# A change to a kernel

A Trainium2 kernel in Tile. Each change is traced through the code before it is run; then its result is given, and at the end why.

## The inputs

From the reference program:

~~~python
kernel_name = 'mk_gps_d2_gnn_r16_e8e491'
~~~

The reference program's inputs, by name, type and shape:

~~~text
x: float32 [625, 512]
src: int32 [10000]
dst: int32 [10000]
edge_type_2: int32 [10000]
L0_gnn_basis1: float32 [30, 512, 512]
L0_gnn_att1: float32 [2, 30]
L0_gnn_gate_w1: float32 [2, 512, 1]
L0_gnn_root1: float32 [512, 512]
L0_gnn_bias1: float32 [512]
L0_gnn_basis2: float32 [30, 512, 512]
L0_gnn_att2: float32 [2, 30]
L0_gnn_gate_w2: float32 [2, 512, 1]
L0_gnn_root2: float32 [512, 512]
L0_gnn_bias2: float32 [512]
L0_mix_kqv_w: float32 [512, 1536]
L0_mix_kqv_b: float32 [1536]
L0_mix_proj_w: float32 [512, 512]
L0_mix_proj_b: float32 [512]
L0_mix_n1_g: float32 [512]
L0_mix_n1_b: float32 [512]
L0_mix_n2_g: float32 [512]
L0_mix_n2_b: float32 [512]
L0_mix_mlp_w1: float32 [512, 512]
L0_mix_mlp_b1: float32 [512]
L0_mix_mlp_w2: float32 [512, 512]
L0_mix_mlp_b2: float32 [512]
L0_mix_w: float32 [256, 512]
L0_ffn_router_w: float32 [64, 512]
L0_ffn_w1: float32 [128, 512]
L0_ffn_b1: float32 [128]
L0_ffn_w2: float32 [512, 128]
L0_ffn_b2: float32 [512]
L1_gnn_norm1_g: float32 [512]
L1_gnn_norm1_b: float32 [512]
L1_gnn_norm2_g: float32 [512]
L1_gnn_norm2_b: float32 [512]
L1_gnn_W_conv: float32 [512, 512]
L1_gnn_b_conv: float32 [512]
L1_gnn_Wq: float32 [512, 512]
L1_gnn_Wk: float32 [512, 512]
L1_gnn_Wv: float32 [512, 512]
L1_gnn_Wo: float32 [512, 512]
L1_gnn_proj: float32 [256, 64]
L1_mix_w_qkv: float32 [1536, 512]
L1_mix_w_proj: float32 [512, 512]
L1_mix_b_proj: float32 [512]
L1_ffn_Wg: float32 [512, 8]
L1_ffn_bg: float32 [8]
L1_ffn_W1: float32 [8, 512, 2048]
L1_ffn_b1: float32 [8, 2048]
L1_ffn_W2: float32 [8, 2048, 512]
L1_ffn_b2: float32 [8, 512]
~~~

## The kernel

This version passes the check below. Parts that the changes do not touch are left out, as marked.

~~~python
from contextlib import ExitStack
import numpy as np
import concourse.bass as bass
import concourse.tile as tile
from concourse import mybir
from concourse.bass import ds
from concourse._compat import with_exitstack
F32 = mybir.dt.float32
F32R = mybir.dt.float32r
F16 = mybir.dt.float16
BF16 = mybir.dt.bfloat16
I32 = mybir.dt.int32
U32 = mybir.dt.uint32
AF = mybir.ActivationFunctionType
OP = mybir.AluOpType
AX = mybir.AxisListType
PSUM = bass.MemoryType.PSUM
N, D = 625, 512
TP, NT = 125, 5
FC, FW = 4, 628
HALF = 314
E = 10000
EP, ET = 125, 80
NB, NR = 30, 2
CAPT = 9
NKEY = 2 * NT
NS = NKEY * CAPT
OD1, OD2 = 320, 352
BLK = 8
@with_exitstack
def gps_kernel(ctx: ExitStack, tc: tile.TileContext, I: dict, out: bass.AP, dbg=None):
    nc = tc.nc
    V, S, G, T, Q = nc.vector, nc.scalar, nc.gpsimd, nc.tensor, nc.sync
    def dump(name, ap):
        if dbg is not None:
            dbg(tc, name, ap)
    cp = ctx.enter_context(tc.tile_pool(name="cp", bufs=1))
    big = ctx.enter_context(tc.tile_pool(name="big", bufs=1))
    sm = ctx.enter_context(tc.tile_pool(name="sm", bufs=2))
    dram = ctx.enter_context(tc.tile_pool(name="dram", bufs=1, space=bass.MemoryType.DRAM))
    top = ExitStack()
    bp_ = []
    NF, NW, NBAS = 8, 8, 6
    def ftile(name, dt=F32):
        return big.tile([128, 2576], dt, tag="F", name=name, bufs=NF)
    def fm(t):
        return t[:, : FC * FW].rearrange("p (c n) -> p c n", c=FC)
    def tm(t):
        return t[:TP, : NT * D].rearrange("p (t d) -> p t d", t=NT)
    def wtile(name, dt=F32):
        return big.tile([128, 2048], dt, tag="W", name=name, bufs=NW)
    def w4(t):
        return t.rearrange("p (c o) -> p c o", c=FC)
    def f32(ap):
        return ap.bitcast(F32)
    jp = cp.tile([128, 128], I32, name="jp")
    G.iota(jp, pattern=[[1, 128]], base=0, channel_multiplier=-1)
    ident = cp.tile([128, 128], F32, name="ident")
    V.tensor_scalar(ident, jp, 0.0, None, op0=OP.is_equal)
    tri = cp.tile([128, 128], BF16, name="tri")
    V.tensor_scalar(tri, jp, 0.0, None, op0=OP.is_gt)
    onesb = cp.tile([128, 128], BF16, name="onesb")
    V.memset(onesb, 1.0)
    ones_r = cp.tile([128, 128], F32R, name="ones_r")
    V.memset(f32(ones_r), 1.0)
    eps5, eps3 = 1e-5, 1e-3
    def colbias(name, n=FC):
        t = cp.tile([128, n], F32, name="c_" + name)
        Q.dma_start(t, I[name])
        return t
    def rowbias(name, tag="rb", src=None, bufs=1):
        a = I[name] if src is None else src
        t = sm.tile([128, D], F32, name="r_" + name, tag=tag, bufs=bufs)
        Q.dma_start(t[:TP], bass.AP(tensor=a.tensor, offset=a.offset, ap=[[0, TP], [1, D]]))
        return t[:TP]
    def split_w(raw, name, lo_eng=None):
        hi = wtile(name + "_hi", F32R)
        lo = wtile(name + "_lo", F32R)
        S.copy(hi, raw)
        (lo_eng or G).tensor_tensor(lo, raw, f32(hi), op=OP.subtract)
        return w4(hi), w4(lo)
    def load_w(src, name, scale=None, lo_eng=None):
        raw = wtile(name + "_raw")
        Q.dma_start(w4(raw), src.rearrange("(c p) o -> p c o", p=128))
        if scale is None:
            return split_w(raw, name, lo_eng)
        hi = wtile(name + "_hi", F32R)
        lo = wtile(name + "_lo", F32R)
        for c in range(FC):
            S.activation(w4(hi)[:, c], w4(raw)[:, c], AF.Copy, scale=scale[:, c : c + 1])
            V.scalar_tensor_tensor(w4(lo)[:, c], w4(raw)[:, c], scale[:, c : c + 1],
                                   f32(w4(hi)[:, c]), op0=OP.mult, op1=OP.subtract)
        return w4(hi), w4(lo)
    def rsqrt(var, eps, p, n):
        r = sm.tile([p, 4, n], F32, name="rsq", tag="rsq")
        ve, vh, y, t = (r[:, k] for k in range(4))
        V.tensor_scalar_add(ve, var, eps)
        V.tensor_single_scalar(t.bitcast(I32), ve.bitcast(I32), 1, op=OP.arith_shift_right)
        V.tensor_scalar(y.bitcast(I32), t.bitcast(I32), -1.0, float(0x5F3759DF), op0=OP.mult, op1=OP.add)
        V.tensor_scalar_mul(vh, ve, -0.5)
        for _ in range(3):
            V.tensor_tensor(t, y, y, op=OP.mult)
            V.tensor_tensor(t, t, vh, op=OP.mult)
            V.scalar_tensor_tensor(y, t, 1.5, y, op0=OP.add, op1=OP.mult)
        return y
    def layernorm(src, eps, dst):
        mv = sm.tile([TP, NT, 2], F32, name="ln_mv", tag="ln_mv")
        for t in range(NT):
            st = sm.tile([TP, 6], F32, name="ln_st", tag="ln_st")
            V.bn_stats(st, src[:, t])
            V.bn_aggr(mv[:, t], st)
        rs = rsqrt(mv[:, :, 1], eps, TP, NT)
        for t in range(NT):
            V.tensor_scalar(dst[:, t], src[:, t], mv[:, t, 0:1], rs[:, t : t + 1],
                            op0=OP.subtract, op1=OP.mult)
    def pad(t):
        V.memset(f32(t)[:, :, N:FW], 0.0)
    L = ExitStack()
    bp_.append(top.enter_context(tc.tile_pool(name="bas", bufs=1)))
    pp = L.enter_context(tc.tile_pool(name="pp", bufs=1, space=PSUM))
    def ps2(name):
        return pp.tile([128, 2, 512], F32, tag="mm", name=name, bufs=2)
    def ps1(name):
        return pp.tile([128, 512], F32, tag="b", name=name, bufs=3)
    def to_fm(src, name, full=None, split=True):
        if split:
            hi, lo = fm(ftile(name + "_hi", F32R)), fm(ftile(name + "_lo", F32R))
            pad(hi)
            pad(lo)
        if full is not None:
            pad(full)
        for t in range(NT):
# ... lines 133 to 136 left out
            if split:
                S.copy(hi[:, :, sl], ps[:, :, :TP])
                V.tensor_tensor(lo[:, :, sl], ps[:, :, :TP], f32(hi[:, :, sl]), op=OP.subtract)
            if full is not None:
                V.tensor_copy(full[:, :, sl], ps[:, :, :TP])
        return (hi, lo) if split else None
    def mm_fm(ps, pairs, m, first=True, last=True):
        n = len(pairs)
        for i, ((wh, wl), (xh, xl)) in enumerate(pairs):
            for c in range(FC):
                wm = slice(128 * m, 128 * m + 128)
                seq = [(wh, xh), (wh, xl), (wl, xh)]
                for j, (w, x) in enumerate(seq):
                    for h in range(2):
                        T.matmul(ps[:, h, :HALF], w[:, c, wm], x[:, c, HALF * h : HALF * h + HALF],
                                 start=first and i == 0 and c == 0 and j == 0,
                                 stop=last and i == n - 1 and c == FC - 1 and j == 2)
    def mm_tm(ps, pairs, t, ncols=512):
        n = len(pairs)
        for i, ((xh, xl), (wh, wl)) in enumerate(pairs):
            for c in range(FC):
                sl = slice(TP * t, TP * t + TP)
                seq = [(xh, wh), (xh, wl), (xl, wh)]
                for j, (x, w) in enumerate(seq):
                    T.matmul(ps, x[:, c, sl], w[:, c, :ncols], start=i == 0 and c == 0 and j == 0,
                             stop=i == n - 1 and c == FC - 1 and j == 2)
    def v2(ps):
        return ps[:, :, :HALF]
    def h2(ap):
        return ap.rearrange("p (h n) -> p h n", h=2)
# ... lines 167 to 170 left out
    for nm in ("src", "dst", "edge_type_2"):
        ti = sm.tile([EP, ET], I32, name="ei_" + nm, tag="ei", bufs=1)
        Q.dma_start(ti, I[nm].rearrange("(p t) -> p t", p=EP))
        tf = cp.tile([EP, ET], F32, name="ef_" + nm)
        V.tensor_copy(tf, ti)
        edges[nm] = tf
    bias1 = colbias("L0_gnn_bias1")
    n1g, n1b = colbias("L0_mix_n1_g"), colbias("L0_mix_n1_b")
# ... lines 179 to 187 left out
    for ly in (1, 2):
        a = I[f"L0_gnn_att{ly}"]
        t = cp.tile([128, NR, NB], F32, name=f"att{ly}")
        Q.dma_start(t, bass.AP(tensor=a.tensor, offset=a.offset, ap=[[0, 128], [NB, NR], [1, NB]]))
        b = cp.tile([120, 144], F32, name=f"attbd{ly}")
        V.memset(b, 0.0)
        for r in range(NR):
            for ic in range(4):
                k = 16 + r * 64 + ic * 16
                Q.dma_start(b[ic * NB : ic * NB + NB, k : k + 1], a[r].rearrange("(b o) -> b o", o=1))
        att[ly] = (t, b)
    xn_t = ftile("xn")
    xn = tm(xn_t)
    layernorm(tm(x_sb), eps5, xn)
    dump("xn", xn)
    AT = [cp.tile([128, NT, FW], F32R, name=f"AT{r}") for r in range(NR)]
    def build_adjacency():
        base = ftile("adj")
        off = [ET * NKEY]
        def carve(p, shape, dt, at=None):
            n = -(-int(np.prod(shape)) * (4 if dt in (F32, I32) else 2) // 4)
            o = off[0] if at is None else at
            if at is None:
                off[0] += n
            t = base[:p, o : o + n]
            t = t if dt == F32 else t.bitcast(dt)
            if len(shape) == 2:
                t = t.rearrange("p (a b) -> p a b", b=shape[1])
            return t
        srcf, dstf, tyf = edges["src"], edges["dst"], edges["edge_type_2"]
        for r in range(NR):
            V.memset(f32(AT[r])[:, :, N:FW], 0.0)
        io10 = carve(128, [NKEY], F32)
        G.iota(io10, pattern=[[1, NKEY]], base=0, channel_multiplier=0,
               allow_small_or_imprecise_dtypes=True)
        ioS = carve(128, [NS], F16)
        G.iota(ioS, pattern=[[1, NS]], base=0, channel_multiplier=0,
               allow_small_or_imprecise_dtypes=True)
        io128 = carve(128, [128], F16)
        G.iota(io128, pattern=[[1, 128]], base=0, channel_multiplier=0,
               allow_small_or_imprecise_dtypes=True)
        it = carve(EP, [ET], F32)
        V.tensor_scalar(it, srcf, float(TP), None, op0=OP.is_ge)
        for k in range(2, NT):
            V.scalar_tensor_tensor(it, srcf, float(TP * k), it, op0=OP.is_ge, op1=OP.add)
        il1 = carve(EP, [ET], F32)
        V.scalar_tensor_tensor(il1, it, -float(TP), srcf, op0=OP.mult, op1=OP.add)
        V.tensor_scalar_add(il1, il1, 1.0)
        j1 = carve(EP, [ET], F32)
        V.tensor_scalar_add(j1, dstf, 1.0)
        key = carve(EP, [ET], F32)
        V.scalar_tensor_tensor(key, tyf, float(NT), it, op0=OP.mult, op1=OP.add)
        oh = carve(EP, [ET, NKEY], BF16)
        V.tensor_tensor(oh, key.rearrange("p (t o) -> p t o", o=1).broadcast_to([EP, ET, NKEY]),
                        io10[:EP].rearrange("p (o k) -> p o k", o=1).broadcast_to([EP, ET, NKEY]),
                        op=OP.is_equal)
        pt = ps1("ab_tot")
        for k in range(NKEY):
            T.matmul(pt[:ET, k : k + 1], oh[:, :, k], onesb[:EP, 0:1], start=True, stop=True)
        totb = carve(ET, [NKEY], BF16)
        V.tensor_copy(totb, pt[:ET, :NKEY])
        pv = carve(ET, [ET, NKEY], BF16)
        V.tensor_tensor(pv, tri[:ET, :ET].rearrange("p (t o) -> p t o", o=1).broadcast_to([ET, ET, NKEY]),
                        totb.rearrange("p (o k) -> p o k", o=1).broadcast_to([ET, ET, NKEY]),
                        op=OP.mult)
        rk = ps2("ab_rank")
        hw = ET * NKEY // 2
        ohf = oh.rearrange("p t k -> p (t k)")
        pvf = pv.rearrange("p t k -> p (t k)")
        for h in range(2):
            T.matmul(rk[:EP, h, :hw], tri[:EP, :EP], ohf[:, hw * h : hw * h + hw], start=True, stop=False)
            T.matmul(rk[:EP, h, :hw], onesb[:ET, :EP], pvf[:, hw * h : hw * h + hw], start=False, stop=True)
        prod = carve(EP, [ET, NKEY], F32, at=0)
        pf = prod.rearrange("p t k -> p (t k)")
        V.tensor_tensor(pf.rearrange("p (h n) -> p h n", h=2), rk[:EP, :, :hw],
                        ohf.rearrange("p (h n) -> p h n", h=2), op=OP.mult)
        pos = carve(EP, [ET], F32)
        V.tensor_reduce(pos, prod, axis=AX.X, op=OP.add)
        pc = ps1("ab_cnt")
        T.matmul(pc[:, :NKEY], onesb[:ET, :], totb, start=True, stop=True)
        cm = carve(128, [1], F32)
        V.tensor_reduce(cm, pc[:, :NKEY], axis=AX.X, op=OP.max)
        flag = cp.tile([128, 1], I32, name="flag")
        V.tensor_copy(flag, cm)
        posi = carve(EP, [ET], I32)
        V.tensor_copy(posi, pos)
        V.tensor_single_scalar(posi, posi, 7, op=OP.arith_shift_right)
        hi = carve(EP, [ET], F32)
        V.tensor_copy(hi, posi)
        slo = carve(EP, [ET], F32)
        V.scalar_tensor_tensor(slo, hi, -128.0, pos, op0=OP.mult, op1=OP.add)
        shi = carve(EP, [ET], F32)
        V.scalar_tensor_tensor(shi, key, float(CAPT), hi, op0=OP.mult, op1=OP.add)
        ioN = carve(128, [N + 1], F16, at=2 * NS)[:, :N]
        G.iota(ioN, pattern=[[1, N]], base=1, channel_multiplier=0,
               allow_small_or_imprecise_dtypes=True)
        pp_ = ps1("ab_perm")
        for t in range(ET):
            sh = sm.tile([EP, 128 + 2 * NS], F16, name="sh", tag="U", bufs=2)
            so = sh[:, :128]
            V.tensor_scalar(so, io128[:EP], slo[:, t : t + 1], None, op0=OP.is_equal)
            hh = sh[:, 128:].rearrange("p (a s) -> p a s", a=2)
            V.tensor_scalar(hh[:, 0], ioS[:EP], shi[:, t : t + 1], il1[:, t : t + 1],
                            op0=OP.is_equal, op1=OP.mult)
            V.tensor_scalar(hh[:, 1], ioS[:EP], shi[:, t : t + 1], j1[:, t : t + 1],
                            op0=OP.is_equal, op1=OP.mult)
            T.matmul(pp_[:, : 2 * NS], so, sh[:, 128:],
                     start=t == 0, stop=t == ET - 1)
        srt = carve(128, [2, NS], F32, at=0)
        S.copy(srt.rearrange("p a s -> p (a s)"), pp_[:, : 2 * NS])
        for k in range(NKEY):
            r, i = divmod(k, NT)
            pa = ps2("ab_a")
            for s in range(CAPT):
                col = k * CAPT + s
                oo = sm.tile([128, N + TP], F16, name="oo", tag="T", bufs=3)
                oi = oo[:, N:]
                V.tensor_scalar(oi, ioN[:, :TP], srt[:, 0, col : col + 1], None, op0=OP.is_equal)
                oj = oo[:, :N]
                V.tensor_scalar(oj, ioN, srt[:, 1, col : col + 1], None, op0=OP.is_equal)
                for jt in range(NT):
                    b, q = divmod(jt, 4)
                    T.matmul(pa[:TP, b, TP * q : TP * q + TP], oj[:, TP * jt : TP * jt + TP], oi,
                             start=s == 0 and q == 0, stop=s == CAPT - 1, skip_group_check=True)
            dst = AT[r][:TP, :, TP * i : TP * i + TP]
            S.copy(dst[:, :4], pa[:TP, 0, : 4 * TP].rearrange("p (q n) -> p q n", q=4))
            S.copy(dst[:, 4], pa[:TP, 1, :TP])
        return flag
    flag = build_adjacency()
    ATf = [dram.tile([NT, TP, FW], F32, name=f"ATf{r}") for r in range(NR)]
    ASf = dram.tile([NT, TP, FW], F32, name="ASf")
    ALLE = (mybir.EngineType.PE, mybir.EngineType.Activation, mybir.EngineType.DVE, mybir.EngineType.Pool, mybir.EngineType.SP)
    def crowded():
        return nc.values_load(flag[0:1, 0:1], min_val=0, max_val=E) > CAPT * 128
    def dense_adjacency():
        iof = sm.tile([128, N], F32, name="iof", tag="T", bufs=3)
        G.iota(iof, pattern=[[1, N]], base=0, channel_multiplier=0, allow_small_or_imprecise_dtypes=True)
        zero = sm.tile([128, N + TP], F16, name="zero", tag="T", bufs=3)
        V.memset(zero, 0.0)
        ecol = {k: I[k].rearrange("(p t) -> p t", p=EP) for k in ("src", "dst", "edge_type_2")}
        def count(part, row, col, r, dst):
            ps = ps2("dn")
            for h in range(2):
                T.matmul(ps[:TP, h, :HALF], zero[:EP, :TP], zero[:EP, :HALF], start=True, stop=False, skip_group_check=True)
            with tc.For_i(0, ET) as t:
                ei = sm.tile([EP, 3], I32, name="dn_i", tag="rb", bufs=1)
                for k, nm in enumerate((row, col, "edge_type_2")):
                    Q.dma_start(ei[:, k : k + 1], ecol[nm][:, ds(t, 1)])
                ef = sm.tile([EP, 4], F32, name="dn_f", tag="gate")
                V.tensor_copy(ef[:, :3], ei)
                V.tensor_scalar_add(ef[:, 0:1], ef[:, 0:1], -float(TP * part))
                V.tensor_single_scalar(ef[:, 3:4], ef[:, 2:3], float(r) if r is not None else 0.0,
                                       op=OP.is_equal if r is not None else OP.is_ge)
                oh = sm.tile([EP, FW + TP], F16, name="dn_o", tag="U", bufs=2)
                V.memset(oh, 0.0)
                V.tensor_scalar(oh[:, FW:], iof[:EP, :TP], ef[:, 0:1], None, op0=OP.is_equal)
                V.tensor_scalar(oh[:, :N], iof[:EP], ef[:, 1:2], ef[:, 3:4], op0=OP.is_equal, op1=OP.mult)
                for h in range(2):
                    T.matmul(ps[:TP, h, :HALF], oh[:, FW:], oh[:, HALF * h : HALF * h + HALF],
                             start=False, stop=False, skip_group_check=True)
            o = sm.tile([TP, FW], F32, name="dn_out", tag="T", bufs=3)
            V.tensor_copy(h2(o), ps[:TP, :, :HALF])
            Q.dma_start(dst, o)
        for part in range(NT):
            for r in range(NR):
                count(part, "dst", "src", r, ATf[r][part])
            count(part, "src", "dst", None, ASf[part])
    dump("AT0", f32(AT[0][:TP]))
    dump("AT1", f32(AT[1][:TP]))
    def mix0():
# ... lines 358 to 362 left out
        for c in range(FC):
# ... lines 364 to 367 left out
            full = sm.tile([128, N], F32, name="hfull", tag="T", bufs=3)
# ... lines 369 to 373 left out
        wT = {}
        wraw = wtile("mixw_raw")
        ww = w4(wraw)[:, :, :256]
        Q.dma_start(ww, I["L0_mix_w"].rearrange("(c p) o -> p c o", p=128))
        wt = wtile("mixw", F32R).rearrange("p (a c o) -> p a c o", a=2, c=FC)
        S.copy(wt[:, 0], ww)
        G.tensor_tensor(wt[:, 1], ww, f32(wt[:, 0]), op=OP.subtract)
        wT = (wt[:, 0], wt[:, 1])
        half_c = cp.tile([128, 2], F32, name="half_c")
        V.memset(half_c, -0.5)
        def feature_side(which, off):
            W = load_w(I["L0_mix_kqv_w"][:, 512 * off : 512 * off + 512], "kqv%d" % off)
            xh, xl = fm(ftile(which + "T_hi", F32R)), fm(ftile(which + "T_lo", F32R))
            pxd = ps1(which + "_xd")
            for m in range(FC):
# ... lines 389 to 393 left out
                sq = sm.tile([128, FW], F32, name="sq", tag="T", bufs=3)
# ... lines 395 to 398 left out
            nxd = sm.tile([TP, 2 * NT], F32, name="nxd", tag="nxd")
# ... lines 400 to 406 left out
        for t, ps, nx in feature_side("k", 0):
            e = sm.tile([TP, 256], F32, name="kpe", tag="U", bufs=2)
# ... lines 409 to 413 left out
        for t, ps, nx in feature_side("q", 1):
            e = sm.tile([TP, 256], F32, name="kpe", tag="U", bufs=2)
# ... lines 416 to 422 left out
        VW = 514
# ... lines 424 to 427 left out
        W = load_w(I["L0_mix_kqv_w"][:, 1024:1536], "kqv2")
        vb = rowbias("L0_mix_kqv_b_v")
        for t in range(NT):
            ps = ps1("v")
            mm_tm(ps[:TP], [(hT, W)], t)
            vf = sm.tile([TP, D], F32, name="vf", tag="U", bufs=2)
# ... lines 434 to 452 left out
        for t in range(NT):
# ... lines 454 to 460 left out
            den = sm.tile([TP, 1], F32, name="den", tag="den")
# ... lines 462 to 466 left out
        W = load_w(I["L0_mix_proj_w"], "proj")
# ... lines 468 to 480 left out
        for c in range(FC):
# ... lines 482 to 485 left out
            full = sm.tile([128, N], F32, name="hfull", tag="T", bufs=3)
# ... lines 487 to 491 left out
        W = load_w(I["L0_mix_mlp_w1"], "mlp1")
        gT = (fm(ftile("gT_hi", F32R)), fm(ftile("gT_lo", F32R)))
        for m in range(FC):
            ps = ps2("mlp1")
            mm_fm(ps, [(W, yT)], m)
            full = sm.tile([128, FW], F32, name="gfull", tag="T", bufs=3)
# ... lines 498 to 500 left out
        W = load_w(I["L0_mix_mlp_w2"], "mlp2")
        b2 = rowbias("L0_mix_mlp_b2")
        for t in range(NT):
            ps = ps1("mlp2")
            mm_tm(ps[:TP], [(gT, W)], t)
            G.tensor_tensor(y2[:, t], y2[:, t], b2, op=OP.add)
            xr = sm.tile([TP, D], F32, name="xr", tag="U", bufs=2)
            Q.dma_start(xr, I["x"][TP * t : TP * t + TP])
            G.tensor_tensor(y2[:, t], y2[:, t], xr, op=OP.add)
            V.tensor_tensor(y2[:, t], y2[:, t], ps[:TP], op=OP.add)
        return y2
    xmix = mix0()
    dump("xmix", xmix)
    def relation_weights(ly, od):
        n = D - od
        at, abd = att[ly]
        raws = [w4(wtile(f"w{ly}_{r}")) for r in range(NR)]
        bd, bp = I[f"basisd{ly}"], I[f"basisp{ly}"]
        for b in range(NB):
            for hf in range(2):
                bt = bp_[0].tile([128, 2, od], F32, tag="B", name="bas", bufs=NBAS)
                Q.dma_start(bt, bd[b, hf])
                for r in range(NR):
                    o = raws[r][:, 2 * hf : 2 * hf + 2, :od]
                    if b == 0:
                        V.tensor_scalar(o, bt, at[:, r, b : b + 1], None, op0=OP.mult)
                    else:
                        V.scalar_tensor_tensor(o, bt, at[:, r, b : b + 1], o, op0=OP.mult, op1=OP.add)
        for blk in range(BLK if n else 0):
            ps = pp.tile([128, 512], F32, tag="cb", name="comb", bufs=1)
            for hf in range(4):
                bt = bp_[0].tile([120, 4, n], F32, tag="B", name="basp", bufs=NBAS)
                Q.dma_start(bt, bp[blk, hf])
                for g in range(4):
                    gg = hf * 4 + g
                    T.matmul(ps[:, :n], abd[:, 16 - gg : 144 - gg], bt[:, g], start=gg == 0, stop=gg == 15)
            for r in range(NR):
                p0 = 64 * (blk % 2)
                S.copy(raws[r][p0 : p0 + 64, blk // 2, od:], ps[64 * r : 64 * r + 64, :n])
        return raws
    def gates(gw, XT, name):
        ps = ps2(name)
        mm_fm(ps, [(gw, XT)], 0)
        gs = sm.tile([2, FW], F32, name=name + "_s", tag="T", bufs=3)
        S.activation(h2(gs), ps[:2, :, :HALF], AF.Sigmoid)
        pt = ps1(name + "_t")
        for t in range(NT):
            T.transpose(pt[:TP, 2 * t : 2 * t + 2], gs[:, TP * t : TP * t + TP], ident[:2, :2])
        g = sm.tile([TP, NT, NR], F32, name=name, tag="gate")
        V.tensor_copy(g.rearrange("p t r -> p (t r)"), pt[:TP, : NT * NR])
        return g
    gate_w = {}
    for ly in (1, 2):
        raw = sm.tile([128, FC, NR], F32, name="gwraw", tag="gwraw")
        Q.dma_start(raw, I[f"gate{ly}"])
        t = cp.tile([128, 2, FC, 2], F32R, name=f"gw{ly}")
        S.copy(t[:, 0], raw)
        V.tensor_tensor(t[:, 1], raw, f32(t[:, 0]), op=OP.subtract)
        gate_w[ly] = t
    def gate_stationary(ly):
        wt = wtile("gate", F32R)
        V.memset(f32(wt[:, :1024]), 0.0)
        v = wt[:, :1024].rearrange("p (a c o) -> p a c o", a=2, c=FC)
        for a in range(2):
            V.tensor_copy(v[:, a, :, :NR], f32(gate_w[ly][:, a]))
        return v[:, 0], v[:, 1]
    def aggregate_dense(src_d, g, r, z):
        for m in range(FC):
            ps = ps2("zd")
            for t in range(NT):
                y = sm.tile([TP, 128], F32, name="yd", tag="U", bufs=2)
                Q.dma_start(y, src_d[:, t, 128 * m : 128 * m + 128])
                V.tensor_scalar(y, y, g[:, t, r : r + 1], None, op0=OP.mult)
                a = sm.tile([TP, FW], F32, name="ad", tag="T", bufs=3)
                Q.dma_start(a, ATf[r][t])
                for h in range(2):
                    T.matmul(ps[:, h, :HALF], y, a[:, HALF * h : HALF * h + HALF], start=t == 0, stop=t == NT - 1)
            S.copy(h2(z[0][:, m]), v2(ps))
            V.tensor_tensor(h2(z[1][:, m]), v2(ps), h2(f32(z[0][:, m])), op=OP.subtract)
    def aggregate(ysrc, g, r, ly):
        yh, yl = ftile("yg_hi", F32R), ftile("yg_lo", F32R)
        yh, yl = tm(yh), tm(yl)
# ... lines 583 to 596 left out
            V.tensor_tensor(h2(zl[:, m]), v2(ps), h2(f32(zh[:, m])), op=OP.subtract)
        return zh, zl
    xm_d = dram.tile([TP, NT, D], F32, name="xm_d")
    Q.dma_start(xm_d, xmix)
    raws = relation_weights(1, OD1)
    xT = to_fm(xn, "xnT")
    g = gates(gate_stationary(1), xT, "gate1")
    xn_d = dram.tile([TP, NT, D], F32, name="xn_d")
    Q.dma_start(xn_d, xn)
    Z = [aggregate(xn, g, r, 1) for r in range(NR)]
    with tc.If(crowded()):
        dense_adjacency()
        for r in range(NR):
            aggregate_dense(xn_d, g, r, Z[r])
    Wr = [split_w(raws[r].rearrange("p c o -> p (c o)"), f"w1_{r}") for r in range(NR)]
    Wroot = load_w(I["L0_gnn_root1"], "root1")
    h1T = fm(ftile("h1T"))
    for m in range(FC):
        ps = ps2("h1")
        mm_fm(ps, [(Wroot, xT), (Wr[0], Z[0]), (Wr[1], Z[1])], m)
        S.activation(h2(h1T[:, m]), v2(ps), AF.Relu, bias=bias1[:, m : m + 1])
    raws = relation_weights(2, OD2)
    hT = (fm(ftile("h1T_hi", F32R)), fm(ftile("h1T_lo", F32R)))
    for m in range(FC):
        S.copy(hT[0][:, m], h1T[:, m])
        V.tensor_tensor(hT[1][:, m], h1T[:, m], f32(hT[0][:, m]), op=OP.subtract)
    h1 = tm(ftile("h1"))
    for t in range(NT):
        ps = ps1("h1t")
        for c in range(FC):
            T.transpose(ps[:TP, 128 * c : 128 * c + 128], h1T[:, c, TP * t : TP * t + TP], ident)
        S.copy(h1[:, t], ps[:TP])
    dump("h1", h1)
    g = gates(gate_stationary(2), hT, "gate2")
    h1_d = dram.tile([TP, NT, D], F32, name="h1_d")
    Q.dma_start(h1_d, h1)
    Z = [aggregate(h1, g, r, 2) for r in range(NR)]
    with tc.If(crowded()):
        for r in range(NR):
            aggregate_dense(h1_d, g, r, Z[r])
    Wr = [split_w(raws[r].rearrange("p c o -> p (c o)"), f"w2_{r}") for r in range(NR)]
    Wroot = load_w(I["L0_gnn_root2"], "root2")
    x1 = tm(ftile("x1"))
    Q.dma_start(x1, xm_d)
    bias2 = rowbias("L0_gnn_bias2")
    for t in range(NT):
        ps = ps1("x1")
        mm_tm(ps[:TP], [(hT, Wroot), (Z[0], Wr[0]), (Z[1], Wr[1])], t)
        G.tensor_tensor(x1[:, t], x1[:, t], bias2, op=OP.add)
        V.tensor_tensor(x1[:, t], x1[:, t], ps[:TP], op=OP.add)
    dump("x1", x1)
    def ffn0(x1):
        lx = ftile("ln2")
        layernorm(x1, eps5, tm(lx))
        xT = to_fm(tm(lx), "x1T")
        raw = wtile("f0raw")
        rw = raw[:, :1024].rearrange("p (a c o) -> p a c o", a=2, c=FC)
        for k in range(2):
            Q.dma_start(rw[:, 0, :, 64 * k : 64 * k + 64], I["L0_ffn_router_w"].rearrange("(c p) o -> p c o", p=128))
        Q.dma_start(rw[:, 1], I["L0_ffn_w1"].rearrange("(c p) o -> p c o", p=128))
        Q.dma_start(raw[:, 1024:1536], I["L0_ffn_w2"])
        hi, lo = wtile("f0hi", F32R), wtile("f0lo", F32R)
        S.copy(hi[:, :1536], raw[:, :1536])
        G.tensor_tensor(lo[:, :1536], raw[:, :1536], f32(hi[:, :1536]), op=OP.subtract)
# ... lines 661 to 663 left out
        lg = sm.tile([64, FW], F32, name="lg", tag="T", bufs=3)
# ... lines 665 to 667 left out
        full = sm.tile([128, FW], F32, name="f0full", tag="T", bufs=3)
        S.activation(h2(full), v2(ps), AF.Gelu, bias=fb1)
# ... lines 670 to 675 left out
        rb = ftile("route")
        r3 = [rb[:TP, 320 * k : 320 * k + 320].rearrange("p (t e) -> p t e", t=NT) for k in range(6)]
        pr, oh, mk, pm, io64, _ = r3
        ptv = pt[:TP, :320].rearrange("p (t e) -> p t e", t=NT)
        mx = sm.tile([TP, NT], F32, name="mx", tag="mx")
        V.tensor_reduce(mx, ptv, axis=AX.X, op=OP.max)
        V.tensor_tensor(pr, ptv, mx.rearrange("p (t o) -> p t o", o=1).broadcast_to([TP, NT, 64]), op=OP.subtract)
        S.activation(pr, pr, AF.Exp)
        V.tensor_reduce(mx, pr, axis=AX.X, op=OP.add)
        V.reciprocal(mx, mx)
        V.tensor_tensor(pr, pr, mx.rearrange("p (t o) -> p t o", o=1).broadcast_to([TP, NT, 64]), op=OP.mult)
        ix = sm.tile([TP, NT, 8], U32, name="ix", tag="ix")
        for t in range(NT):
            m8 = sm.tile([TP, 8], F32, name="m8", tag="m8")
            V.max(m8, pr[:, t])
            V.max_index(ix[:, t], m8, pr[:, t])
        ixf = sm.tile([TP, NT, 2], F32, name="ixf", tag="ixf")
        V.tensor_copy(ixf, ix[:, :, :2])
        G.iota(io64, pattern=[[0, NT], [1, 64]], base=0, channel_multiplier=0, allow_small_or_imprecise_dtypes=True)
        V.tensor_tensor(oh, io64, ixf[:, :, 0:1].broadcast_to([TP, NT, 64]), op=OP.is_equal)
        V.tensor_tensor(mk, io64, ixf[:, :, 1:2].broadcast_to([TP, NT, 64]), op=OP.is_equal)
        V.tensor_tensor(mk, mk, oh, op=OP.add)
        mb = sm.tile([TP, NT, 64], BF16, name="mb", tag="T", bufs=3)
        V.tensor_copy(mb, mk)
        V.tensor_tensor(pm, pr, mk, op=OP.mult)
# ... lines 701 to 708 left out
        gk = sm.tile([TP, NT], F32, name="gk", tag="gk")
        V.tensor_reduce(gk, pm, axis=AX.X, op=OP.add)
# ... lines 711 to 723 left out
    ex = ctx.enter_context(tc.tile_pool(name="ex", bufs=1))
    def xtile(name, dt=F32):
        return ex.tile([128, 2576], dt, tag="X", name=name, bufs=1)
    def bn_cols(src, g, name):
        mv = ex.tile([128, FC, 2], F32, name=name + "_mv", tag="bn_mv", bufs=2)
        for c in range(FC):
            st = ex.tile([128, 2, 6], F32, name="bn_st", tag="bn_st", bufs=2)
            V.bn_stats(st[:, 0], src[:, c, :512])
            V.bn_stats(st[:, 1], src[:, c, 512:N])
            V.bn_aggr(mv[:, c], st)
        y = rsqrt(mv[:, :, 1], eps5, 128, FC)
        sc = ex.tile([128, FC], F32, name=name + "_sc", tag="bn_sc", bufs=2)
        V.tensor_tensor(sc, y, g, op=OP.mult)
        return mv, sc
    def layer1(x2):
# ... lines 739 to 743 left out
        AS = AT[1]
# ... lines 745 to 751 left out
        ones_r = sm.tile([128, 128], F32R, name="ones_r", tag="U", bufs=2)
        V.memset(f32(ones_r), 1.0)
        ps = ps2("deg")
        for t in range(NT):
            for h in range(2):
                T.matmul(ps[:, h, :HALF], ones_r[:TP], AS[:TP, t, HALF * h : HALF * h + HALF],
                         start=t == 0, stop=t == NT - 1)
        rdeg = wtile("rdeg")[:, :FW]
        V.tensor_scalar_max(h2(rdeg), v2(ps), 1.0)
        V.reciprocal(rdeg, rdeg)
# ... lines 762 to 767 left out
        for t in range(NT):
# ... lines 769 to 772 left out
            V.tensor_tensor(xbl[:, t], ps[:TP], f32(xbh[:, t]), op=OP.subtract)
        Wc = load_w(I["L1_gnn_W_conv"], "wconv")
        ah, al = fm(ftile("agg_hi", F32R)), fm(ftile("agg_lo", F32R))
        for m in range(FC):
# ... lines 777 to 783 left out
            fl = sm.tile([128, FW], F32, name="agf", tag="T", bufs=3)
# ... lines 785 to 787 left out
        with tc.If(crowded()):
            onesf = sm.tile([128, 128], F32, name="onesf", tag="U", bufs=2)
            V.memset(onesf, 1.0)
            for m in range(-1, FC):
                ps = ps2("aggd")
                for t in range(NT):
                    a = sm.tile([TP, FW], F32, name="asd", tag="T", bufs=3)
# ... lines 795 to 803 left out
                else:
                    fl = sm.tile([128, FW], F32, name="agf", tag="T", bufs=3)
# ... lines 806 to 813 left out
        def raw_w(name):
            w = wtile(name)
            Q.dma_start(w4(w), I[name].rearrange("(c p) o -> p c o", p=128))
            return w4(w)
        sc4 = 64.0 ** -0.25
        pj = sm.tile([128, 256], F32, name="projT", tag="U", bufs=2)
        for k in range(2):
            Q.dma_start(pj[64 * k : 64 * k + 64], I["L1_gnn_proj"])
        hb = ex.tile([128, 2], F32, name="hb", tag="hb", bufs=1)
        V.memset(hb, 0.0)
        V.memset(hb[0:64, 0:1], 0.5)
        V.memset(hb[64:128, 1:2], 0.5)
        sa = wtile("att_small").rearrange("p (k c n) -> p k c n", k=4, c=FC)
        expu = {}
        for k, nm in enumerate(("Wq", "Wk")):
            W = raw_w("L1_gnn_" + nm)
            ps = ps1(nm).rearrange("p (c n) -> p c n", c=FC)
            for m in range(FC):
                for c in range(FC):
                    T.matmul(ps[:, m], W[:, c, 128 * m : 128 * m + 128], full[:, c, :128], start=c == 0, stop=c == FC - 1)
            tq, sq = sa[:, 2 * k], sa[:, 2 * k + 1]
            S.activation(tq, ps, AF.Copy, scale=sc4)
            S.activation(sq, tq, AF.Square)
            pd = ps1("diag")
            for c in range(FC):
                T.matmul(pd[:, 2 * c : 2 * c + 2], sq[:, c], hb, start=True, stop=True)
            dg = ex.tile([128, 8], F32, name="dg", tag="dg", bufs=2)
            V.tensor_copy(dg, pd[:, :8])
            eu = wtile("expu" + nm).rearrange("p (h m) -> p h m", h=8)
            expu[nm] = eu
            for hg in range(2):
                pu = ps2("u")
                puv = pu.rearrange("p b (h m) -> p (b h) m", m=256)
                for hh in range(4):
                    h = 4 * hg + hh
                    po = 64 * (h % 2)
                    T.matmul(puv[:, 2 * (hh % 2) + hh // 2], tq[po : po + 64, h // 2], pj[po : po + 64], start=True, stop=True)
                mx = ex.tile([128, 4], F32, name="umax", tag="umax", bufs=2)
                V.tensor_reduce(mx, puv, axis=AX.X, op=OP.max)
                if nm == "Wk":
                    pt = ps1("kmaxT")
                    T.transpose(pt[:4, :128], mx, ident)
                    m1 = ex.tile([4, 1], F32, name="kmax1", tag="kmax1", bufs=2)
                    V.tensor_reduce(m1, pt[:4, :128], axis=AX.X, op=OP.max)
                    dgm = ex.tile([4, 4 + 128], F32, name="kmaxd", tag="kmaxd", bufs=2)
                    V.tensor_scalar(dgm[:, :4], ident[:4, :4], m1, None, op0=OP.mult)
                    V.memset(dgm[:, 4:], 1.0)
                    pb = ps1("kmaxB")
                    T.matmul(pb[:, :4], dgm[:, 4:], dgm[:, :4], start=True, stop=True)
                    V.tensor_copy(mx, pb[:, :4])
                nb = ex.tile([128, 4], F32, name="unb", tag="unb", bufs=2)
                V.scalar_tensor_tensor(nb.rearrange("p (b k) -> p b k", b=2), mx.rearrange("p (b k) -> p b k", b=2), -1.0,
                                       dg[:, 4 * hg : 4 * hg + 4].rearrange("p (k b) -> p b k", b=2),
                                       op0=OP.mult, op1=OP.subtract)
                for hh in range(4):
                    q = 2 * (hh % 2) + hh // 2
                    S.activation(eu[:, 4 * hg + hh], puv[:, q], AF.Exp, bias=nb[:, q : q + 1])
                ev = eu[:, 4 * hg : 4 * hg + 4]
                V.tensor_scalar(ev, ev, 1.0 / 16, 1e-6, op0=OP.mult, op1=OP.add)
        W = raw_w("L1_gnn_Wv")
# ... lines 874 to 876 left out
        av = sm.tile([128, 8, 65], F32, name="av", tag="T", bufs=3)
        V.memset(av[:, :, 64:65], 1.0)
        S.copy(av[:, :, :64], ps.rearrange("p (h d) -> p h d", h=8))
        kv = wtile("att_kv")[:, : 2 * 8 * 65].rearrange("p (m h d) -> p m h d", m=2, h=8)
        for mc in range(2):
            ps = ps2("akv")
            for h in range(8):
                T.matmul(ps[:, h // 4, 65 * (h % 4) : 65 * (h % 4) + 65],
                         expu["Wk"][:, h, 128 * mc : 128 * mc + 128], av[:, h], start=True, stop=True)
            for b in range(2):
                S.copy(kv[:, mc, 4 * b : 4 * b + 4], ps[:, b, :260].rearrange("p (h d) -> p h d", h=4))
        qT = wtile("att_qT").rearrange("p (k n) -> p k n", n=128)
        for b in range(4):
            pt = ps1("qfT").rearrange("p (k n) -> p k n", n=128)
            for k in range(4):
                h, mc = divmod(4 * b + k, 2)
                T.transpose(pt[:, k], expu["Wq"][:, h, 128 * mc : 128 * mc + 128], ident)
            (V.tensor_copy if b % 2 else S.copy)(qT[:, 4 * b : 4 * b + 4], pt)
        ps = ps2("attn")
# ... lines 896 to 899 left out
        at = sm.tile([128, 8, 64], F32, name="attn", tag="T", bufs=3)
        for b in range(2):
            pv = ps[:, b, :260].rearrange("p (h d) -> p h d", h=4)
            z = ex.tile([128, 4, 1], F32, name="z", tag="az", bufs=2)
            V.tensor_scalar_add(z, pv[:, :, 64:65], 1e-6)
            V.reciprocal(z, z)
            V.tensor_tensor(at[:, 4 * b : 4 * b + 4], pv[:, :, :64], z.broadcast_to([128, 4, 64]), op=OP.mult)
        pt = ps1("attnT").rearrange("p (c n) -> p c n", c=FC)
        atf = at.rearrange("p h d -> p (h d)")
        for c in range(FC):
            T.transpose(pt[:, c], atf[:, 128 * c : 128 * c + 128], ident)
        atT = sm.tile([128, FC, 128], F32, name="attnT", tag="T", bufs=3)
        S.copy(atT, pt)
        W = raw_w("L1_gnn_Wo")
# ... lines 914 to 917 left out
        ao = sm.tile([128, FC, 128], F32, name="ao", tag="U", bufs=2)
# ... lines 919 to 927 left out
        def phi(dst, ps, view, p):
            e = sm.tile([128, FW], F32, name="phi", tag="T", bufs=3)[:p]
            e = h2(e) if view else e[:, :D]
            S.activation(e, ps, AF.Exp)
            V.tensor_scalar_min(e, e, 1.0)
            V.scalar_tensor_tensor(dst, ps, 0.0, e, op0=OP.max, op1=OP.add)
        wqkv = I["L1_mix_w_qkv"]
        W = load_w(wqkv[:, 512:1024], "mk")
# ... lines 936 to 940 left out
        W = load_w(wqkv[:, 1024:], "mv")
# ... lines 942 to 946 left out
        W = load_w(wqkv[:, :512], "mq")
# ... lines 948 to 957 left out
        bd = sm.tile([128, FC, 128], F32, name="bd", tag="U", bufs=2)
# ... lines 959 to 969 left out
        W = load_w(I["L1_mix_w_proj"], "mproj")
        bb = ex.tile([128, FC], F32, name="bb", tag="bb", bufs=2)
        V.tensor_tensor(bb, bproj, b2n, op=OP.add)
# ... lines 973 to 990 left out
    raw = ex.tile([128, FC, 8], F32, name="wg", tag="wg", bufs=1)
    Q.dma_start(raw, I["Wg"])
    bgc = ex.tile([8, 1], F32, name="bg", tag="bg", bufs=1)
    Q.dma_start(bgc, I["bg"])
    wt = wtile("wgp", F32R)
    V.memset(f32(wt[:, :1024]), 0.0)
    wv = wt[:, :1024].rearrange("p (a c o) -> p a c o", a=2, c=FC)
# ... lines 998 to 1001 left out
    lg = sm.tile([8, FW], F32, name="lg1", tag="T", bufs=3)
# ... lines 1003 to 1006 left out
    rt = sm.tile([TP, 8, NT, 8], F32, name="rt", tag="U", bufs=2)
    lgt, m8, oh1, oh2, cmb, io8 = (rt[:, k] for k in range(6))
    V.tensor_copy(lgt, pt[:TP, :40].rearrange("p (t e) -> p t e", t=NT))
    ix = sm.tile([TP, NT, 8], U32, name="ix", tag="ix")
# ... lines 1011 to 1013 left out
    ixf = sm.tile([TP, NT, 2], F32, name="ixf", tag="ixf")
    V.tensor_copy(ixf, ix[:, :, :2])
    G.iota(io8, pattern=[[0, NT], [1, 8]], base=0, channel_multiplier=0, allow_small_or_imprecise_dtypes=True)
    V.tensor_tensor(oh1, io8, ixf[:, :, 0:1].broadcast_to([TP, NT, 8]), op=OP.is_equal)
    V.tensor_tensor(oh2, io8, ixf[:, :, 1:2].broadcast_to([TP, NT, 8]), op=OP.is_equal)
    w12 = ex.tile([TP, 2, NT, 1], F32, name="w12", tag="w12", bufs=2)
    V.tensor_tensor(w12[:, 1], m8[:, :, 1:2], m8[:, :, 0:1], op=OP.subtract)
# ... lines 1021 to 1025 left out
    mb = ex.tile([TP, NT, 8], BF16, name="mb1", tag="mb1", bufs=1)
    V.tensor_tensor(mb, oh1, oh2, op=OP.add)
    V.tensor_tensor(oh2, oh2, w12[:, 1].broadcast_to([TP, NT, 8]), op=OP.mult)
    V.tensor_tensor(cmb, cmb, oh2, op=OP.add)
# ... lines 1030 to 1032 left out
    ky = ex.tile([128, 3, 8], F32, name="ky", tag="ky", bufs=1)
# ... lines 1034 to 1036 left out
    ei = ex.tile([TP, 8], U32, name="ei", tag="eidx", bufs=1)
    V.max_index(ei, ky[:TP, 1], ky[:TP, 0])
    ef = ex.tile([TP, 8], F32, name="ef", tag="ef", bufs=1)
    V.tensor_copy(ef, ei)
    eidx = ex.tile([TP, 8], I32, name="eidx", tag="eii", bufs=1)
    V.tensor_copy(eidx, ef)
    cs = ex.tile([TP, 8, NT], F32, name="cs", tag="cs", bufs=1)
    for p in range(8):
        V.tensor_scalar(oh1, io8, ef[:, p : p + 1], None, op0=OP.is_equal)
        V.tensor_tensor(oh1, oh1, cmb, op=OP.mult)
        V.tensor_reduce(cs[:, p], oh1, axis=AX.X, op=OP.add)
    na = ex.tile([TP, 2], I32, name="na", tag="na", bufs=1)
    nf = ex.tile([TP, 8], F32, name="nf", tag="nf", bufs=1)
    V.tensor_scalar(nf, ky[:TP, 1], 1.0, None, op0=OP.is_ge)
    V.tensor_reduce(ky[:TP, 2, 0:1], nf, axis=AX.X, op=OP.add)
    V.tensor_copy(na[:, 0:1], ky[:TP, 2, 0:1])
# ... lines 1053 to 1056 left out
    with tc.tile_pool(name="fy", bufs=1, space=PSUM) as fy:
        def expert(e, wts, b1, b2):
            ys = [fy.tile([128, 512], F32, tag="y", name=f"y{t}", bufs=5) for t in range(NT)]
            def hidden(f2):
                raw = wtile("fraw").rearrange("p (k w o) -> p k w o", k=2, w=2)
                for k in range(2):
                    Q.dma_start(raw[:, k, 0], I["W1"][ds(e, 1), 2 * f2 + k].rearrange("e p c j -> (e p) (c j)"))
                    Q.dma_start(raw[:, k, 1], I["W2"][ds(e, 1), 2 * f2 + k].rearrange("e p o -> (e p) o"))
                hi, lo = wtile("fhi", F32R), wtile("flo", F32R)
                S.copy(hi, raw.rearrange("p k w o -> p (k w o)"))
                G.tensor_tensor(lo, raw.rearrange("p k w o -> p (k w o)"), f32(hi), op=OP.subtract)
                return [w.rearrange("p (k w o) -> p k w o", k=2, w=2) for w in (hi, lo)]
            for f2 in range(8):
                hv, lv = hidden(f2)
                for k in range(2):
# ... lines 1072 to 1074 left out
                    ht = big.tile([128, 2576], F32R, tag="F", name="hT", bufs=NF)[:, : 2 * FW]
                    ht = ht.rearrange("p (a n) -> p a n", a=2)
                    for h in range(2):
                        hs = slice(HALF * h, HALF * h + HALF)
                        ps = fy.tile([128, 512], F32, tag="h", name="hps", bufs=3)
# ... lines 1080 to 1083 left out
                        fl = sm.tile([128, FW], F32, name="hfull", tag="T", bufs=3)[:, :HALF]
# ... lines 1085 to 1091 left out
            for t in range(NT):
                yb = sm.tile([TP, D], F32, name="yb", tag="U", bufs=2)
                V.tensor_tensor(yb, ys[t][:TP], b2, op=OP.add)
                V.scalar_tensor_tensor(x3[:, t], yb, wts[:, t : t + 1], x3[:, t], op0=OP.mult, op1=OP.add)
        def expert_bias(e):
            b1 = ex.tile([128, 16], F32, name="eb1", tag="eb1", bufs=2)
            Q.dma_start(b1, I["b1"][ds(e, 1)].rearrange("e p f -> (e p) f"))
            b2 = sm.tile([TP, D], F32, name="eb2", tag="rb", bufs=1)
            Q.dma_start(b2, I["L1_ffn_b2"][ds(e, 1)].broadcast_to([TP, D]))
            return b1, b2
# ... lines 1102 to 1105 left out
        cs_d = dram.tile([8, TP, NT], F32, name="cs_d")
        Q.dma_start(cs_d.rearrange("k p t -> p k t"), cs)
        ei_d = dram.tile([1, 8], I32, name="ei_d")
        Q.dma_start(ei_d, eidx[0:1])
        nact = nc.values_load(na[0:1, 0:1], min_val=0, max_val=8)
        with tc.For_i(2, nact) as p:
            cw = ex.tile([TP, NT], F32, name="cw", tag="cw", bufs=1)
            Q.dma_start(cw, cs_d[ds(p, 1)].rearrange("k p t -> (k p) t"))
            el = ex.tile([1, 1], I32, name="el", tag="el", bufs=1)
# ... lines 1115 to 1120 left out
def layout(inputs):
    a = {k: np.ascontiguousarray(v) for k, v in inputs.items()}
    o = {}
    def col(v):
        return np.ascontiguousarray(v.reshape(-1, 128).T)
    for k in ("x", "src", "dst", "edge_type_2", "L0_gnn_att1", "L0_gnn_att2", "L0_gnn_root1", "L0_gnn_root2",
              "L0_gnn_bias2", "L0_mix_kqv_w", "L0_mix_proj_w", "L0_mix_proj_b", "L0_mix_mlp_w1",
              "L0_mix_mlp_w2", "L0_mix_mlp_b2", "L0_ffn_b2", "L1_gnn_W_conv", "L1_gnn_Wq", "L1_gnn_Wk",
              "L1_gnn_Wv", "L1_gnn_Wo", "L1_ffn_b2"):
        o[k] = a[k]
    for k in ("L0_gnn_bias1", "L0_mix_n1_g", "L0_mix_n1_b", "L0_mix_n2_g", "L0_mix_n2_b", "L0_mix_mlp_b1",
              "L0_ffn_b1", "L1_gnn_norm1_g", "L1_gnn_norm1_b", "L1_gnn_norm2_g", "L1_gnn_norm2_b",
              "L1_gnn_b_conv", "L1_mix_b_proj"):
        o[k] = col(a[k])
    o["L0_mix_kqv_b_c"] = col(a["L0_mix_kqv_b"][:1024])
    o["L0_mix_kqv_b_v"] = a["L0_mix_kqv_b"][1024:].copy()
    for k in ("L0_mix_w", "L0_ffn_router_w", "L0_ffn_w1", "L0_ffn_w2", "L1_gnn_proj", "L1_mix_w_qkv", "L1_mix_w_proj"):
        o[k] = np.ascontiguousarray(a[k].T)
    for ly, od in ((1, OD1), (2, OD2)):
        b = a[f"L0_gnn_basis{ly}"]
        o[f"basisd{ly}"] = np.ascontiguousarray(
            b[:, :, :od].reshape(NB, 2, 2, 128, od).transpose(0, 1, 3, 2, 4))
        n = D - od
        o[f"basisp{ly}"] = np.ascontiguousarray(
            b[:, :, od:].reshape(NB, BLK, 4, 4, 4, n).transpose(1, 3, 2, 0, 4, 5).reshape(BLK, 4, 120, 4, n))
        g = a[f"L0_gnn_gate_w{ly}"].reshape(2, 4, 128)
        o[f"gate{ly}"] = np.ascontiguousarray(g.transpose(2, 1, 0))
    o["Wg"] = np.ascontiguousarray(a["L1_ffn_Wg"].reshape(4, 128, 8).transpose(1, 0, 2))
    o["bg"] = a["L1_ffn_bg"].reshape(8, 1).copy()
# ... lines 1150 to 1153 left out
def kernel(**inputs):
    import concourse.bacc as bacc
    from concourse.bass_utils import run_bass_kernel_spmd
    nc = bacc.Bacc("TRN2", target_bir_lowering=False, num_devices=1)
    arrays = {f"in_{k}": v for k, v in layout(inputs).items()}
    I = {k[3:]: nc.dram_tensor(k, v.shape, mybir.dt.from_np(v.dtype), kind="ExternalInput").ap()
         for k, v in arrays.items()}
    out = nc.dram_tensor("out_0", (N, D), F32, kind="ExternalOutput").ap()
    with tile.TileContext(nc) as tc:
        gps_kernel(tc, I, out)
    r = run_bass_kernel_spmd(nc, [arrays], core_ids=[0])
    return r.results[0]["out_0"]
~~~

## The check

Each version is built for the chip and then run in the instruction-level simulator with its race detector on. The run must end, and the outputs must be finite and agree with the reference within bounds. A version can fail by a data race, a semaphore race, a deadlock, NaN or inf, wrong values, a read of memory that it has not written, or a refusal by the build. The simulator fills memory that was never written with NaN and refuses most reads of bytes that still belong to an earlier tile. Tile gives a tile its slot at its first write; tiles of one tag take their slots in the order in which the code first writes them, while other ready work may be reordered; a deadlock over slots is found when the kernel is built.

## Change 1, to the kernel above

~~~diff
--- before.py
+++ after.py
@@ -40,7 +40,7 @@
     dram = ctx.enter_context(tc.tile_pool(name="dram", bufs=1, space=bass.MemoryType.DRAM))
     top = ExitStack()
     bp_ = []
-    NF, NW, NBAS = 8, 8, 6
+    NF, NW, NBAS = 8, 6, 5
     def ftile(name, dt=F32):
         return big.tile([128, 2576], dt, tag="F", name=name, bufs=NF)
     def fm(t):
@@ -220,7 +220,7 @@
         io10 = carve(128, [NKEY], F32)
         G.iota(io10, pattern=[[1, NKEY]], base=0, channel_multiplier=0,
                allow_small_or_imprecise_dtypes=True)
-        ioS = carve(128, [NS], F16)
+        ioS = carve(128, [NS], F32)
         G.iota(ioS, pattern=[[1, NS]], base=0, channel_multiplier=0,
                allow_small_or_imprecise_dtypes=True)
         io128 = carve(128, [128], F16)
@@ -281,20 +281,20 @@
         ioN = carve(128, [N + 1], F16, at=2 * NS)[:, :N]
         G.iota(ioN, pattern=[[1, N]], base=1, channel_multiplier=0,
                allow_small_or_imprecise_dtypes=True)
+        pk = carve(EP, [2 * ET], F16)
+        pkv = pk.rearrange("p (t a) -> p t a", a=2)
+        V.tensor_copy(pkv[:, :, 0], il1)
+        V.tensor_copy(pkv[:, :, 1], j1)
+        pk = pk.bitcast(F32)
         pp_ = ps1("ab_perm")
         for t in range(ET):
             sh = sm.tile([EP, 128 + 2 * NS], F16, name="sh", tag="U", bufs=2)
-            so = sh[:, :128]
-            V.tensor_scalar(so, io128[:EP], slo[:, t : t + 1], None, op0=OP.is_equal)
-            hh = sh[:, 128:].rearrange("p (a s) -> p a s", a=2)
-            V.tensor_scalar(hh[:, 0], ioS[:EP], shi[:, t : t + 1], il1[:, t : t + 1],
+            V.tensor_scalar(sh[:, :128], io128[:EP], slo[:, t : t + 1], None, op0=OP.is_equal)
+            V.tensor_scalar(sh[:, 128:].bitcast(F32), ioS[:EP], shi[:, t : t + 1], pk[:, t : t + 1],
                             op0=OP.is_equal, op1=OP.mult)
-            V.tensor_scalar(hh[:, 1], ioS[:EP], shi[:, t : t + 1], j1[:, t : t + 1],
-                            op0=OP.is_equal, op1=OP.mult)
-            T.matmul(pp_[:, : 2 * NS], so, sh[:, 128:],
-                     start=t == 0, stop=t == ET - 1)
-        srt = carve(128, [2, NS], F32, at=0)
-        S.copy(srt.rearrange("p a s -> p (a s)"), pp_[:, : 2 * NS])
+            T.matmul(pp_[:, : 2 * NS], sh[:, :128], sh[:, 128:], start=t == 0, stop=t == ET - 1)
+        srt = carve(128, [NS, 2], F32, at=0)
+        S.copy(srt.rearrange("p s a -> p (s a)"), pp_[:, : 2 * NS])
         for k in range(NKEY):
             r, i = divmod(k, NT)
             pa = ps2("ab_a")
@@ -302,9 +302,9 @@
                 col = k * CAPT + s
                 oo = sm.tile([128, N + TP], F16, name="oo", tag="T", bufs=3)
                 oi = oo[:, N:]
-                V.tensor_scalar(oi, ioN[:, :TP], srt[:, 0, col : col + 1], None, op0=OP.is_equal)
+                V.tensor_scalar(oi, ioN[:, :TP], srt[:, col, 0:1], None, op0=OP.is_equal)
                 oj = oo[:, :N]
-                V.tensor_scalar(oj, ioN, srt[:, 1, col : col + 1], None, op0=OP.is_equal)
+                V.tensor_scalar(oj, ioN, srt[:, col, 1:2], None, op0=OP.is_equal)
                 for jt in range(NT):
                     b, q = divmod(jt, 4)
                     T.matmul(pa[:TP, b, TP * q : TP * q + TP], oj[:, TP * jt : TP * jt + TP], oi,
@@ -514,7 +514,7 @@
     def relation_weights(ly, od):
         n = D - od
         at, abd = att[ly]
-        raws = [w4(wtile(f"w{ly}_{r}")) for r in range(NR)]
+        raws = [w4(big.tile([128, 2048], F32, tag="R", name=f"w{ly}_{r}", bufs=2)) for r in range(NR)]
         bd, bp = I[f"basisd{ly}"], I[f"basisp{ly}"]
         for b in range(NB):
             for hf in range(2):
~~~

### Trace

Step 1. The hunks, in order.
- Hunk 1: `NF, NW, NBAS = 8, 6, 5`. Tag "W" of pool big goes from 8 to 6 slots and tag "B" of pool bas from 6 to 5.
- Hunk 2: `ioS` is carved as F32 instead of F16, so every later automatic carve in the "adj" tile moves.
- Hunk 3: a new carve `pk` (160 F16) is filled from il1 and j1 and viewed as 80 F32. One `tensor_scalar` per t replaces two, and `srt` becomes [NS, 2].
- Hunk 4: the srt column indices follow the new shape.
- Hunk 5: the relation weights `raws` leave tag "W" for a new tag "R" with 2 slots in big.

Step 2. Space. A W slot is 2048 * 4 = 8192 bytes per partition. Before, 8 slots took 65536. Now 6 take 49152 and two R slots take 16384, together 65536 again. Tag B loses one slot. The total does not grow, so space gives no refusal.

Step 3. Does the "adj" tile still hold every carve? It has 2576 words, and off starts at 80 * 10 = 800.
- io10 ends at 810, ioS (now 90 words) at 900, io128 at 964.
- it ends at 1044, il1 at 1124, j1 at 1204, key at 1284.
- oh (400 words) ends at 1684, totb at 1689, pv at 2089.
- pos ends at 2169, cm at 2170, posi at 2250, hi at 2330, slo at 2410, shi at 2490.
- pk takes 160 * 2 / 4 = 80 words and ends at 2570.

2570 is below 2576, with 6 words left. Besides prod, the `at=` carves are ioN at words 180 to 493 and srt at 0 to 180. They do not meet each other, and both lie inside the 800 words of prod, whose last reader `V.tensor_reduce(pos, prod, ...)` stands earlier in the code. All are views of one tile, so the access history orders them.

Step 4. Is the packed value exact? pkv[:, :, 0] holds il1 (1 to 125) in the low half of each word, and pkv[:, :, 1] holds j1 (1 to 625) in the high half. Both are exact in F16. The high half runs from 0x3C00 to 0x60E2. Read as fp32, its exponent field is neither all zeros nor all ones, so the word is a normal number. `op0=OP.is_equal` gives 1.0 or 0.0, and the multiply by pk returns the same bits or 0x00000000. ScalarE and GpSimd take no part in it. VectorE computes in fp32, and multiplication by 1.0 keeps all 24 significant bits.

Step 5. Operands of that instruction. `sh[:, 128:]` is 180 F16 starting 256 bytes into the tile, so its F32 view is 90 elements, aligned to 4 bytes. `ioS[:EP]` is [125, 90]. shi and pk are both F32 [P, 1] scalars, which meets the Trainium skill's VectorE rule that two pointer scalars share a dtype. il1 and j1 are written long before the two `tensor_copy` lines that build pk. The sh tile is wholly written, 128 + 180 = 308 columns, before its matmul.

Step 6. The layout after the matmul. Column 2s of pp_ carries il1 and column 2s + 1 carries j1, for s from 0 to 89. `srt.rearrange("p s a -> p (s a)")` receives them in that order, so srt[:, col, 0:1] is the row index and srt[:, col, 1:2] the column index. For k = 0, s = 0 the column is 0. For k = 5, s = 4 it is 49. For k = 9, s = 8 it is 89, the last. oi uses index 0 and oj index 1, as they did before. The adjacency is unchanged.

Step 7. Tag B with 5 slots. In `relation_weights` each bas tile is loaded and read by two VectorE instructions, and each basp tile by four matmuls. One live tile suffices for progress, so five only shorten the prefetch.

Step 8. Tag R. w1_0 and w1_1 fill its two slots. w2_0 would take a slot after the last read of w1_0, which is in the `Wr = [split_w(...)]` line of layer 1. That line stands before `raws = relation_weights(2, OD2)`, so R by itself makes no cycle, provided the layer-1 work can finish.

Step 9. Can tag W with 6 slots carry layer 1? The gate tile from `gate_stationary(1)` is last read by the gate matmuls, so it can be released. Parts of aggregate are left out and are not counted here. Then the printed lines run:
- `Wr = [split_w(raws[r]..., f"w1_{r}") for r in range(NR)]` first writes w1_0_hi, w1_0_lo, w1_1_hi and w1_1_lo: 4 slots.
- `Wroot = load_w(I["L0_gnn_root1"], "root1")` first writes root1_raw by `Q.dma_start`: slot 5.
- `S.copy(hi, raw)` first writes root1_hi: slot 6.
- `(lo_eng or G).tensor_tensor(lo, raw, f32(hi), op=OP.subtract)` first writes root1_lo: a seventh slot.

Step 10. Which of the six can be released before that seventh write? root1_raw is read by the very subtract that needs the slot. root1_hi is read by it too, and by the matmuls after it. The four w1 tiles are last read in `mm_fm(ps, [(Wroot, xT), (Wr[0], Z[0]), (Wr[1], Z[1])], m)` at m = 3. Already at m = 0, c = 0, the third product (wl, xh) reads root1_lo, and the Wr pairs come after the Wroot pair in the same accumulation. So every release depends, directly or through those matmuls, on root1_lo being written.

Step 11. Could reordering help? Tiles of one tag are first written in code order, so Wroot cannot go ahead of Wr, and nothing drops a Wr tile early. In the version before, W had 8 slots. raws took two, freed after the split, and the peak here of 7 fitted. Moving raws to R removes tiles that are already dead at this point, so it relieves nothing while two slots are lost.

Step 12. The same shape recurs in layer 2 with `load_w(I["L0_gnn_root2"], "root2")`: 4 + 3 = 7 again. Expert loading needs only fraw, fhi and flo at once and fits in 6.

Step 13. Weighing. The packing and the carves close, by the exact multiply and by 2570 of 2576 words. The slot cycle at root1_lo holds on every schedule, since seven W tiles must be live at once with six slots. It should be found when the kernel is built, before anything runs. The forecast is a deadlock over tag "W".

Verdict before the run: it deadlocks (chance of passing: 3 in 100).

### Result

The version deadlocked.

~~~text
DeadlockException: Deadlock detected!
Tile root1_lo_4154 (needed by I-4156, InstTensorTensor from kernel.py::80) is waiting for a slot of tag 'W' of pool 'big' (bufs=6); all of that tag's slots are held by root1_hi_4153, root1_raw_4151, w1_0_hi_4143, w1_0_lo_4144, w1_1_hi_4147, w1_1_lo_4148.
Tile r_L0_ffn_b2_5937 (needed by I-5938, InstDMACopy from kernel.py::74) is waiting for a slot of tag 'rb' of pool 'sm' (bufs=1); all of that tag's slots are held by r_L0_gnn_bias2_5541.
Tile h1_4306 (needed by I-4307, InstMatmult from kernel.py::151) is waiting for a slot of tag 'mm' of pool 'pp' (bufs=2); all of that tag's slots are held by h1_4158, h1_4232.
If the tiles on a line above must be live at the same time, raise bufs= for their tag or give some of them another tag.
  line 1162, in kernel: with tile.TileContext(nc) as tc:
~~~

## Trying a fix

Steps 9 to 12 found this fault: root1_lo_4154 is the seventh W tile, and the six named holders wait on it. h1_4306 and r_L0_ffn_b2_5937 wait downstream. The repair must keep one root-load tile outside W in both layers; each raw fits an R slot freed by a split.

~~~diff
--- before.py
+++ after.py
@@ -80,6 +80,6 @@
         (lo_eng or G).tensor_tensor(lo, raw, f32(hi), op=OP.subtract)
         return w4(hi), w4(lo)
-    def load_w(src, name, scale=None, lo_eng=None):
-        raw = wtile(name + "_raw")
+    def load_w(src, name, scale=None, lo_eng=None, raw=None):
+        raw = wtile(name + "_raw") if raw is None else raw
         Q.dma_start(w4(raw), src.rearrange("(c p) o -> p c o", p=128))
         if scale is None:
@@ -610,5 +610,6 @@
             aggregate_dense(xn_d, g, r, Z[r])
     Wr = [split_w(raws[r].rearrange("p c o -> p (c o)"), f"w1_{r}") for r in range(NR)]
-    Wroot = load_w(I["L0_gnn_root1"], "root1")
+    Wroot = load_w(I["L0_gnn_root1"], "root1",
+                   raw=big.tile([128, 2048], F32, tag="R", name="root1_raw", bufs=2))
     h1T = fm(ftile("h1T"))
     for m in range(FC):
@@ -636,5 +637,6 @@
             aggregate_dense(h1_d, g, r, Z[r])
     Wr = [split_w(raws[r].rearrange("p c o -> p (c o)"), f"w2_{r}") for r in range(NR)]
-    Wroot = load_w(I["L0_gnn_root2"], "root2")
+    Wroot = load_w(I["L0_gnn_root2"], "root2",
+                   raw=big.tile([128, 2048], F32, tag="R", name="root2_raw", bufs=2))
     x1 = tm(ftile("x1"))
     Q.dma_start(x1, xm_d)
~~~

Each layer now holds four split relation tiles plus root hi and lo: exactly six W slots. The root raw takes R after w1_0 or w2_0 is split, and its own subtract releases it, so R keeps two slots and no cycle forms. The slot totals do not grow. The remaining risk is a later W peak in left-out lines that the first deadlock hid, or a fault in the packed sort; the printed lines show neither. Chance of passing: 87 in 100.

The patched version passed the check.

The pass confirms that six W slots and two R slots serve both root loads, though neither layer's edit was tested alone, and the patched version was not run on a chip. The patch cures the fault and keeps all of the change. It gives up an overlap: the load of `root1_raw` now waits for a relation split. "The repair must keep one root-load tile outside W" is false: loading `Wroot` before `Wr` also peaks at six.

## Why change 1 failed

The deciding rule, that a tile takes its slot at its first write and that first writes within a tag follow code order, comes from the check's text. Before the change tag W had 8 slots, and the `raws` tiles then in it were dead after the split, so seven live tiles fitted.

On a chip. The build stops while the instructions are being ordered, so no program exists and nothing reaches a chip.

The trace in hindsight. The forecast was right, and steps 9 and 10 decided it. Recounted: the carves end at 2570 of 2576 words, tags W and R total 49152 + 16384 = 65536 bytes, the column is 49 for k = 5 and s = 4, and 625 is 0x60E2 in F16. Since all six holders are named, the left-out aggregate lines hold no W slot at this point. The layer 2 shortage of step 12 was not reached in the failing version. The patched version mends it too, with `root2_raw` in tag R. Its pass shows that the later W loads, the expert load of step 12 among them, fit six slots, and that the packed sort of steps 4 to 6 gives values within the bounds.

To carry over. When a change lowers `bufs` of a tag, walk the first writes of that tag in code order and count the tiles that cannot yet be released at each one. A temporary such as `root1_raw` counts until its own last reader has run, so loading it after long-lived tiles of the same tag can cost an extra slot.
